# A change to a kernel

A Trainium2 kernel in raw Bass. Each change is traced through the code before it is run; then its result is given, and at the end why.

## The inputs

From the reference program:

~~~python
kernel_name = 'mk_sandwich_d2_jaxref_r8_6951f2'
~~~

The reference program's inputs, by name, type and shape:

~~~text
L0_attn_x: float32 [16, 512, 128]
L0_attn_A: float32 [128]
L0_attn_B: float32 [128, 128]
L0_attn_W: float32 [128, 128]
L0_attn_b: float32 [128]
L0_ffn_n1_w: float32 [128]
L0_ffn_n2_w: float32 [128]
L0_ffn_wq: float32 [128, 128]
L0_ffn_wk: float32 [128, 128]
L0_ffn_wv: float32 [128, 128]
L0_ffn_wo: float32 [128, 128]
L0_ffn_qn_w: float32 [8]
L0_ffn_kn_w: float32 [8]
L0_ffn_gate_w: float32 [4, 128]
L0_ffn_e0_up: float32 [256, 128]
L0_ffn_e0_down: float32 [128, 256]
L0_ffn_e1_w1: float32 [256, 128]
L0_ffn_e1_w2: float32 [256, 128]
L0_ffn_e1_down: float32 [128, 256]
L0_ffn_e2_l1: float32 [256, 128]
L0_ffn_e2_l2: float32 [256, 256]
L0_ffn_e2_l3: float32 [256, 256]
L0_ffn_e2_l4: float32 [128, 256]
L0_ffn_e3_down: float32 [128, 128]
L0_ffn_e3_up: float32 [256, 128]
L0_ffn_e3_out: float32 [128, 256]
L1_attn_Wa_w: float32 [32, 128]
L1_attn_Wa_b: float32 [32]
L1_attn_log_gamma: float32 []
L1_attn_WB_w: float32 [32, 128]
L1_attn_WB_b: float32 [32]
L1_attn_WC_w: float32 [128, 32]
L1_attn_WC_b: float32 [128]
L1_attn_D_skip: float32 [128]
L1_attn_ln_w: float32 [128]
L1_attn_ln_b: float32 [128]
L1_ffn_w_gate: int32 [384, 128]
L1_ffn_w_up: int32 [384, 128]
L1_ffn_w_down: int32 [128, 384]
~~~

## The kernel

This version passes the check below. Parts that the changes do not touch are left out, as marked.

~~~python
import math
from contextlib import ExitStack
import numpy as np
import concourse.bass as bass
from concourse import mybir
F32 = mybir.dt.float32
BF16 = mybir.dt.bfloat16
I32 = mybir.dt.int32
ALU = mybir.AluOpType
ACT = mybir.ActivationFunctionType
AX = mybir.AxisListType
P = 128
B, T, D = 16, 512, 128
NT = T // P
# ... lines 15 to 17 left out
HEADS, HD = 16, 8
PAIRS = HEADS // 2
# ... lines 20 to 22 left out
STATE = 32
FREQS = STATE // 2
SLOTS = 6
# ... lines 26 to 35 left out
def constant_table():
# ... lines 37 to 41 left out
    row = np.arange(P)
    same = (row[:, None] // 64 == row[None, :] // 64) & (row[:, None] % PAIRS == row[None, :] % PAIRS)
    put("headmean", same / HD)
    n, f = np.arange(STATE)[:, None], np.arange(FREQS)[None, :]
    turn = 2 * np.pi * ((n * f) % STATE) / STATE
# ... lines 47 to 52 left out
    for half in range(2):
        for j in range(4):
            rows, cols = slice(STATE * j, STATE * (j + 1)), slice(FREQS * (4 * half + j), FREQS * (4 * half + j + 1))
# ... lines 56 to 62 left out
    put("earlier", np.tile((e[None, :] < e[:, None]).astype(float).reshape(1, 16), (P, 1)))
    return c.astype(np.float32)
def pipeline(eng, depth, *stages, unroll=2):
    lead = -(-(depth + 1) // unroll) * unroll
    def peeled(step):
        for s, work in stages:
            if 0 <= step - s < B:
                work((step - s) // unroll, (step - s) % unroll)
    for step in range(lead):
        peeled(step)
    with eng.Fori(0, (B - lead) // unroll) as i:
        for n in range(unroll):
            for s, work in stages:
                p = (n - s) % unroll
                work(i + (lead + n - s - p) // unroll, p)
    for step in range(B, B + depth - 1):
        peeled(step)
def counted(n):
    return max(n, 0) if isinstance(n, int) else n
def in_twos(eng, first, second):
    first(0, 0)
    with eng.Fori(0, B // 2 - 1) as i:
# ... lines 85 to 88 left out
    last = B // 2 - 1
# ... lines 90 to 92 left out
def tiles(buf, b):
    return buf[:, bass.ds(b * NT, NT), :]
def per_tile(stat):
    return stat.unsqueeze(2).to_broadcast([P, NT, D])
def layer_stats(nc, dve, src, stats, moments):
    for t in range(NT):
        nc.vector.bn_stats(stats[:, t, :], src[:, t, :])
# ... lines 100 to 103 left out
def build(nc, io):
    with ExitStack() as whole:
        def sb(name, shape, dt=F32, ctx=whole):
            return ctx.enter_context(nc.sbuf_tensor(name, shape, dt))
# ... lines 108 to 110 left out
        ident = const[:, COLS["ident"][0]:COLS["ident"][1]]
        minus_half = sb("minus_half", [P, 16])
        bank = [whole.enter_context(nc.psum_tensor(f"bank{n}", [P, 512], F32)) for n in range(8)]
        stack = nc.dram_tensor("qk_parts", (B, 3, 2, P, T), BF16, kind="Internal").ap()
        values = nc.dram_tensor("v_ones", (B, P, NT * HEADS * (HD + 1)), F32, kind="Internal").ap()
        common = dict(scratch=(stack, values), nc=nc, io=io, X=X, XL=XL, const=const, ident=ident, minus_half=minus_half, bank=bank)
        for phase in PHASES:
            with ExitStack() as ctx:
                phase(ctx=ctx, sb=lambda name, shape, dt=F32, ctx=ctx: sb(name, shape, dt, ctx),
                      sem=lambda name, ctx=ctx: ctx.enter_context(nc.semaphore(name)), **common)
def const_part(const, name, rows=P):
    return const[0:rows, COLS[name][0]:COLS[name][1]]
def bcast_rows(ap, n=P):
    return ap.rearrange("(a n) -> a n", a=1).to_broadcast([n, ap.shape[0]])
def column(ap):
    return ap.rearrange("(n a) -> n a", a=1)
def first_layer(nc, io, X, XL, const, ident, minus_half, bank, ctx, sb, sem, scratch):
    BT, WT = sb("s1_BT", [P, P]), sb("s1_WT", [P, P])
    Acol, Arow = sb("s1_A", [P, 1]), sb("s1_Abc", [P, T])
# ... lines 130 to 134 left out
    xT, h = sb("s1_xT", [P, 2, T]), sb("s1_h", [P, 2, T])
    loaded, x_in = sem("s1_loaded"), [sem(f"s1_x{n}") for n in range(4)]
# ... lines 137 to 143 left out
    STAGES, PEELED = 5, 6
    with nc.Block() as block:
        @block.sync
        def _(sp):
            sp.dma_start(const[:, :], io["consts"][:, :]).then_inc(loaded, 16)
            for n in range(4):
                sp.dma_start(X[:, n * PIECE:(n + 1) * PIECE, :], x_dram[:, n * PIECE:(n + 1) * PIECE, :]).then_inc(x_in[n], 16)
                if n == 0:
                    sp.dma_start(BT[:, :], io["BT"][:, :]).then_inc(loaded, 16)
                    sp.dma_start(WT[:, :], io["WT"][:, :]).then_inc(loaded, 16)
                    sp.dma_start(Acol[:, :], column(io["A"])).then_inc(loaded, 16)
                    for t in range(NT):
                        sp.dma_start(bias[:, t * D:(t + 1) * D], io["b"].rearrange("(a f) -> a f", a=1)).then_inc(loaded, 16)
        @block.vector
        def _(dve):
            nc.vector.memset(ones[:, :], 1.0)
            nc.vector.memset(minus_half[:, :], -0.5).then_inc(filled, 1)
            dve.wait_ge(loaded, LOADS)
            nc.vector.tensor_copy(Arow[:, :], Acol[:, :].to_broadcast([P, T]))
            def x_stats(i, p):
                b = 2 * i + p
                if isinstance(b, int):
# ... lines 166 to 172 left out
            def normalise(i, p):
# ... lines 174 to 176 left out
                for t in range(NT):
                    last = nc.vector.tensor_scalar(xl[:, p, t, :], X[:, b * NT + t, :], moments[:, p, 0, t, 0:1],
                                                   rstd[:, p, 0, t:t + 1], ALU.subtract, ALU.mult)
# ... lines 180 to 192 left out
            def normalise_y(i, p):
# ... lines 194 to 196 left out
                for t in range(NT):
                    last = nc.vector.tensor_scalar(z[:, p, t, :], y_bank[p][:, t * P:(t + 1) * P], moments[:, p, 1, t, 0:1],
                                                   rstd[:, p, 1, t:t + 1], ALU.subtract, ALU.mult)
                last.then_inc(z_ready, 1)
                dve.drain()
            pipeline(dve, STAGES, (4, normalise_y), (0, x_stats), (1, normalise), (3, y_stats), (2, scan))
        @block.gpsimd
        def _(pool):
# ... lines 205 to 215 left out
            pipeline(pool, STAGES, (4, add), (0, invert_x), (3, invert_y))
        @block.scalar
        def _(act):
# ... lines 219 to 223 left out
            pipeline(act, STAGES, (1, copy_xT))
        @block.tensor
        def _(pe):
            pe.wait_ge(loaded, LOADS)
            pe.wait_ge(filled, 1)
            def turn(i, p):
# ... lines 230 to 232 left out
                for t in range(NT):
                    last = nc.tensor.transpose(xT_bank[p][:, t * P:(t + 1) * P], xl[:, p, t, :], ident)
                last.then_inc(turned, 1)
            def project(i, p):
# ... lines 237 to 247 left out
                                            start=False, stop=(t == NT - 1))
                last.then_inc(y_ready, 1)
            pipeline(pe, STAGES, (3, output), (2, project), (1, turn))
# ... lines 251 to 257 stand in the diff
    ve, rstd = sb("q_ve", [P, 2, 2, NT]), sb("q_rstd", [P, 2, 2, NT])
    h, hT = sb("q_h", [P, 2, NT, D]), sb("q_hT", [P, 2, T])
    sq, rroot, qn, rest = sb("q_sq", [P, 2, 2, T]), sb("q_rroot", [P, 2, 2, T]), sb("q_qn", [P, 2, 2, T]), sb("q_rest", [P, 2, 2, T])
    parts = sb("q_parts", [P, 2, 3, 2, T], BF16)
    v1 = sb("q_v1", [P, 2, NT, HEADS, HD + 1])
    loaded, filled = sem("q_loaded"), sem("q_filled")
# ... lines 264 to 270 left out
    stack, values = scratch
    with nc.Block() as block:
        @block.sync
        def _(sp):
            for dst, name in ((Wq, "WqT"), (Wk, "WkT"), (Wv, "WvT")):
                sp.dma_start(dst[:, :], io[name][:, :]).then_inc(loaded, 16)
            for n, name in enumerate(("n1_w", "qn_w", "kn_w")):
                sp.dma_start(cols[:, n:n + 1], column(io[name])).then_inc(loaded, 16)
            def store_v(i, p):
                b = 2 * i + p
                sp.wait_ge(v1_ready, b + 1)
                sp.dma_start(values[bass.ds(b, 1), :, :].rearrange("a p n -> (a p) n"),
                             v1[:, p, :, :, :].rearrange("p t h d -> p (t h d)")).then_inc(v_stored[p], 16)
            def store(i, p):
                b = 2 * i + p
# ... lines 286 to 292 stand in the diff
        def _(dve):
            nc.vector.memset(cols[:, 3:4], RMS_EPS)
            nc.vector.memset(v1[:, :, :, :, HD:HD + 1].rearrange("p a t h d -> p (a t h) d"), 1.0).then_inc(filled, 1)
            dve.wait_ge(loaded, 96)
            def x_stats(i, p):
# ... lines 298 to 302 left out
            def normalise(i, p):
# ... lines 304 to 306 left out
                for t in range(NT):
                    nc.vector.tensor_scalar(XL[:, b * NT + t, :], X[:, b * NT + t, :], moments[:, p, t, 0:1], rstd[:, p, 0, t:t + 1],
                                            ALU.subtract, ALU.mult)
                    last = nc.vector.tensor_scalar(h[:, p, t, :], X[:, b * NT + t, :], moments[:, p, t, 0:1], rstd[:, p, 1, t:t + 1],
                                                   ALU.subtract, ALU.mult)
                last.then_inc(h_ready, 1)
                dve.drain()
            def norm(i, p):
# ... lines 315 to 318 left out
                                               ALU.mult).then_inc(qn_ready, 1)
            def leave(i, p):
                b = 2 * i + p
# ... lines 322 to 328 stand in the diff
                pool.wait_ge(var1, 2 * i + p + 1)
                nc.gpsimd.tensor_tensor(rstd[:, p, :, :], ve[:, p, :, :], minus_half[:, 0:2 * NT].rearrange("p (a t) -> p a t", a=2),
                                        ALU.pow).then_inc(rstd1, 1)
            def low(i, p):
# ... lines 333 to 339 stand in the diff
            act.wait_ge(filled, 1)
            def copy_hT(i, p):
                b = 2 * i + p
# ... lines 343 to 345 left out
            def squares(i, p):
# ... lines 347 to 353 left out
                nc.scalar.activation(v1[:, p, :, :, 0:HD], v_bank[:, :].rearrange("p (t h d) -> p t h d", t=NT, h=HEADS),
                                     ACT.Copy).then_inc(v1_ready, 1)
            def roots(i, p):
# ... lines 357 to 363 left out
            def high(i, p):
                act.wait_ge(qn_ready, 2 * i + p + 1)
                act.wait_ge(stored[p], 16 * i)
                nc.scalar.activation(parts[:, p, 0, :, :], qn[:, p, :, :], ACT.Copy).then_inc(high_ready, 1)
# ... lines 368 to 374 stand in the diff
            def turn(i, p):
                b = 2 * i + p
                pe.wait_ge(h_ready, b + 1)
                pe.wait_ge(hT_ready, b)
                for t in range(NT):
                    last = nc.tensor.transpose(hT_bank[:, t * P:(t + 1) * P], h[:, p, t, :], ident)
                last.then_inc(turned, 1)
            def project(i, p):
# ... lines 383 to 391 left out
            def means(i, p):
                b = 2 * i + p
                pe.wait_ge(sq_ready, b + 1)
                pe.wait_ge(rroot_ready, b)
# ... lines 396 to 402 stand in the diff
GROUPS = HEADS // GROUP
SCORES = UNITS * GROUPS
LAST_OF_TILE = {max(k for k, u in enumerate(SCORE_UNITS) if u[0] == kt): kt for kt in range(NT)}
def order_of_work():
    for g in range(GROUPS):
        for k in range(UNITS):
# ... lines 409 to 414 left out
            if g and k == 8:
                yield "turn", g - 1, 0
# ... lines 417 to 420 left out
            if g == 2 and k == 6:
                yield "shift", 0, 0
    yield "values", 3, 2
    yield "values", 3, 3
    yield "turn", 3, 0
    yield "project", 0, 0
    yield "shift", 1, 0
def attention_layer(nc, io, X, XL, const, ident, minus_half, bank, ctx, sb, sem, scratch):
    stack, values = scratch
    Q, K = sb("a_Q", [P, 2, PAIRS, T], BF16), sb("a_K", [P, 2, 2, PAIRS, T], BF16)
    V = sb("a_V", [P, 2, NT, HEADS, HD + 1])
    Wo = sb("a_Wo", [P, WIDE])
    identb, maskb = sb("a_identb", [P, P], BF16), sb("a_maskb", [P, P], BF16)
# ... lines 434 to 444 stand in the diff
    max_ready, max_taken, nparts_ready, shift_turned = sem("a_max_ready"), sem("a_max_taken"), sem("a_nparts"), sem("a_shift_turned")
    shift_copied, shift_in = sem("a_shift_copied"), [sem("a_shift_in0"), sem("a_shift_in1")]
    pv_done, outT_ready, turned, ao_ready = sem("a_pv_done"), sem("a_outT_ready"), sem("a_turned"), sem("a_ao_ready")
    ao_turned, aoT_ready, wo_ready, wo_taken = sem("a_ao_turned"), sem("a_aoT_ready"), sem("a_wo_ready"), sem("a_wo_taken")
    pool_tick = sem("a_pool_tick")
    score_bank, max_bank, pv_bank, turn_bank, misc_bank = bank[0:3], bank[3:5], bank[5], bank[6], bank[7]
    SCALE = float(HD) ** -0.5
    n_pv = GROUPS * NT
    def stack_count(b, p):
        return ((b + p) // 2 + 1) * 192 if isinstance(b, int) else (b - p) * 96 + 192 * (p + 1)
    def v_count(b, p):
        return (b // 2 + 1) * 16 if isinstance(b, int) else (b - p) * 8 + 16
    def run(eng, step):
        for g in range(GROUPS):
            for k in range(UNITS):
                step("max", g, k, -1, 1)
            if g == 1:
                step("shift", 0, 0, -1, 1)
        step("shift", 1, 0, -1, 1)
        with eng.Fori(0, B // 2 - 1) as i:
            for p in range(2):
                for kind, g, k in order_of_work():
                    step(kind, g, k, 2 * i + p, p)
        for b in (B - 2, B - 1):
# ... lines 469 to 507 stand in the diff
                if kind == "score":
# ... lines 509 to 515 stand in the diff
                    for x, j in enumerate(heads):
                        h = GROUP * g + j
                        last = nc.tensor.matmul(score_bank[n % 3][:, x * wide:(x + 1) * wide], K[0:SHIFTED, p, h % 2, h // 2, kt * P:(kt + 1) * P],
                                                Q[0:SHIFTED, p, h // 2, kt * P:T], start=True, stop=True)
                    last.then_inc(score_ready, 1)
                if kind == "max":
                    n = g * UNITS + k
                    qt, heads = MAX_UNITS[k]
                    if k == 0 and g % 2 == 0:
                        pe.wait_ge(stacked[mp][g // 2], stack_count(b, p))
                    pe.wait_ge(max_taken, m * SCORES + max(n - 1, 0))
                    wide = P * (qt + 1)
                    for x, j in enumerate(heads):
                        h = GROUP * g + j
                        at = x * wide
                        nc.tensor.matmul(max_bank[n % 2][:, at:at + wide], Q[0:ROWS, mp, h // 2, qt * P:(qt + 1) * P],
                                         K[0:ROWS, mp, h % 2, h // 2, 0:wide], start=True, stop=False)
                        last = nc.tensor.matmul(max_bank[n % 2][:, at + wide - P:at + wide], identb[:, :], maskb[:, :],
                                                start=False, stop=True)
                    last.then_inc(max_ready, 1)
                if kind == "values":
# ... lines 537 to 542 left out
                    for j in range(GROUP):
                        last = nc.tensor.matmul(pv_bank[32 * j:32 * j + HD + 1, kt * P:T], V[:, p, kt, GROUP * g + j, :], E[kt][:, j, :],
                                                start=(kt == 0), stop=(kt == NT - 1))
                    last.then_inc(pv_done, 1)
                if kind == "turn":
# ... lines 548 to 552 left out
                    for t in range(NT):
                        last = nc.tensor.transpose(turn_bank[:, t * P:(t + 1) * P], outT[:, t * P:(t + 1) * P], ident)
                    last.then_inc(turned, 1)
                if kind == "project":
                    pe.wait_ge(ao_ready, (b + 1) * GROUPS)
                    for t in range(NT):
                        last = nc.tensor.transpose(turn_bank[:, t * P:(t + 1) * P], ao[:, t, :], ident)
                    last.then_inc(ao_turned, 1)
                    pe.wait_ge(aoT_ready, b + 1)
                    pe.wait_ge(shift_copied, 2 * m if isinstance(b, int) and m == B else 2 * m + 1)
# ... lines 563 to 566 left out
                if kind == "shift":
                    pe.wait_ge(nparts_ready, 2 * m + g + 1)
                    if g == 0:
                        pe.wait_ge(shift_copied, 2 * m)
                    elif isinstance(b, int) and b < 0:
                        pe.wait_ge(shift_copied, 1)
                    else:
                        pe.wait_ge(wo_taken, b + 1)
# ... lines 575 to 584 stand in the diff
                    n = g * UNITS + k
                    kt, heads = SCORE_UNITS[k]
                    act.wait_ge(score_ready, b * SCORES + n + 1)
                    if g:
                        act.wait_ge(pv_done, b * n_pv + (g - 1) * NT + kt + 1)
                    wide = T - P * kt
                    nc.scalar.activation(E[kt][:, heads[0]:heads[-1] + 1, :],
                                         score_bank[n % 3][:, 0:len(heads) * wide].rearrange("p (h q) -> p h q", q=wide),
                                         ACT.Exp, scale=SCALE).then_inc(exp_done, 1)
                if kind == "values" and k == NT - 1:
                    act.wait_ge(pv_done, b * n_pv + g * NT + NT)
                    act.wait_ge(turned, b * GROUPS + g)
                    nc.scalar.activation(outT[:, :], pv_bank[:, :], ACT.Copy).then_inc(outT_ready, 1)
                if kind == "project":
                    act.wait_ge(ao_turned, b + 1)
# ... lines 600 to 629 stand in the diff
                if kind == "max":
                    n = g * UNITS + k
                    qt, heads = MAX_UNITS[k]
                    dve.wait_ge(max_ready, m * SCORES + n + 1)
                    if k == 0:
                        dve.wait_ge(nparts_ready, 2 * m)
                    wide, h0, nh = P * (qt + 1), GROUP * g + heads[0], len(heads)
                    src = max_bank[n % 2][:, 0:nh * wide].rearrange("p (h q) -> p h q", q=wide)
# ... lines 638 to 641 left out
                    else:
                        dst = neg[:, qt, :, h0 // 2:h0 // 2 + 2].rearrange("p r a -> p a r")
                        src = src.rearrange("p (a r) q -> p a r q", r=2)
                    nc.vector.tensor_reduce(out=dst, in_=src, axis=AX.X, op=ALU.max, negate=True).then_inc(max_taken, 1)
                if kind == "turn":
                    dve.wait_ge(turned, b * GROUPS + g + 1)
                    o = turn_bank[:, :].rearrange("p (n c) -> p n c", c=32)
                    nc.vector.reciprocal(inv[:, :], o[:, :, HD])
                    dve.drain()
                    nc.vector.tensor_tensor(ao[:, :, 32 * g:32 * g + 32].rearrange("p t (j d) -> p t j d", d=HD),
                                            o[:, :, 0:HD].rearrange("p (t j) d -> p t j d", t=NT),
                                            inv[:, :].rearrange("p (t j) -> p t j", t=NT).unsqueeze(3).to_broadcast([P, NT, GROUP, HD]),
                                            ALU.mult).then_inc(ao_ready, 1)
                    dve.drain()
                if kind == "project":
                    dve.wait_ge(wo_ready, b + 1)
                    dst = XL[:, bass.ds(b * NT, NT), MASKED:D]
                    nc.vector.tensor_tensor(dst, misc_bank[:, 0:NT * WIDE].rearrange("p (t f) -> p t f", t=NT), dst, ALU.add).then_inc(wo_taken, 1)
# ... lines 660 to 666 stand in the diff
                    kt = LAST_OF_TILE[k]
                    pool.wait_ge(exp_done, b * SCORES + g * UNITS + k + 1)
                    pool.sem_inc(pool_tick, 1)
                    nc.gpsimd.affine_select(out=E[kt][:, :, 0:P], in_=E[kt][:, :, 0:P], compare_op=ALU.is_ge, fill=0.0, base=0,
                                            pattern=[[0, GROUP], [1, P]], channel_multiplier=-1).then_inc(kept, 1)
                if kind == "max" and g % 2 == 1 and k == UNITS - 1:
                    hf = g // 2
                    pool.wait_ge(max_taken, m * SCORES + (g + 1) * UNITS)
                    pool.wait_ge(shift_turned, 2 * m + hf)
                    pool.sem_inc(pool_tick, 1)
# ... lines 677 to 689 stand in the diff
HC2 = 2
MOE_ORDER = [("up", "e0u", "x", 1, 2), ("up", "e1a", "x", 1, 2), ("up", "e1b", "x", 1, 2), ("up", "e2a", "x", 1, 2),
             ("out", 0), ("up", "e3a", "x", 1, 1), ("up", "e2b", "G1", 2, 2), ("out", 1), ("up", "e3b", "G3", 1, 2),
# ... lines 693 to 695 left out
MOE_TO = {"e0u": "H0", "e1a": "S1", "e1b": "H1", "e2a": "G1", "e3a": "G3", "e2b": "G2", "e3b": "H3", "e2c": "G4"}
MOE_LAST = {0: "H0", 1: "H1", 2: "G4", 3: "H3"}
def expert_layer(nc, io, X, XL, const, ident, minus_half, bank, ctx, sb, sem, scratch):
    STAGES = 6
# ... lines 700 to 708 left out
    xfT = sb("e_xfT", [P, 2, T])
    hid = {name: sb(f"e_{name}", [P, 1 if name == "G3" else HC2, T]) for name in ("H0", "S1", "H1", "G1", "G2", "G3", "G4", "H3")}
    euler = sb("e_euler", [P, NT * EXPERTS])
    lg, part, pr, tv = (sb(f"e_{x}", [P, NT, EXPERTS]) for x in ("lg", "part", "pr", "tv"))
    top, cmp1, cmp2 = sb("e_top", [P, NT]), sb("e_cmp1", [P, NT, EXPERTS, EXPERTS]), sb("e_cmp2", [P, NT, EXPERTS, EXPERTS])
    wts = sb("e_wts", [P, NT, EXPERTS])
    loaded, filled = sem("e_loaded"), sem("e_filled")
# ... lines 716 to 724 left out
    def up_free(eng, n, b):
# ... lines 726 to 728 left out
        if name == "e1b":
            eng.wait_ge(mul_done, b + 1)
        else:
            eng.wait_ge(act_done, b * n_act + act_at[name] + 1)
    def made(eng, name, b):
        if name == "H1":
            eng.wait_ge(mul_done, b + 1)
        elif name != "x":
            src = [k for k, v in MOE_TO.items() if v == name][0]
            eng.wait_ge(act_done, b * n_act + act_at[src] + 1)
    with nc.Block() as block:
        @block.sync
        def _(sp):
            for name, w in W.items():
                sp.dma_start(w[:, :, :], io[name + "T"].rearrange("(c p) f -> p c f", p=P)).then_inc(loaded, 16)
            for e in range(EXPERTS):
                n = 1 if io[f"d{e}T"].shape[0] == P else 2
                sp.dma_start(down[:, e, 0:n, :], io[f"d{e}T"].rearrange("(c p) f -> p c f", p=P)).then_inc(loaded, 16)
            sp.dma_start(gate[:, :], io["gateT"][:, :]).then_inc(loaded, 16)
            sp.dma_start(n2w[:, :], column(io["n2_w"])).then_inc(loaded, 16)
        @block.tensor
        def _(pe):
            pe.wait_ge(loaded, LOADS)
            def turn(i, p):
# ... lines 753 to 755 left out
                for t in range(NT):
                    last = nc.tensor.transpose(xT_bank[:, t * P:(t + 1) * P], xf[:, p, t, :], ident)
# ... lines 758 to 766 left out
            def experts(i, p, steps):
                b = 2 * i + p
                for step in steps:
                    if step[0] == "up":
                        _, name, src, n_in, n_chunks = step
                        n = up_at[name]
                        up_free(pe, n, b)
                        made(pe, src, b)
                        for c in range(n_chunks):
                            for k in range(n_in):
                                rhs = xfT[:, p, :] if src == "x" else hid[src][:, k, :]
# ... lines 778 to 792 left out
            pipeline(pe, STAGES, (3, lambda i, p: experts(i, p, MOE_ORDER[:half])), (2, score),
                     (3, lambda i, p: experts(i, p, MOE_ORDER[half:])), (1, turn))
        @block.scalar
        def _(act):
            act.wait_ge(loaded, LOADS)
# ... lines 798 to 815 left out
            pipeline(act, STAGES, (3, functions), (1, copy_xfT))
        @block.gpsimd
        def _(pool):
# ... lines 819 to 823 left out
            def exponentials(i, p):
                pool.wait_ge(diff_ready, 2 * i + p + 1)
                nc.gpsimd.tensor_tensor(pr[:, :, :].rearrange("p t e -> p (t e)"), euler[:, :],
                                        part[:, :, :].rearrange("p t e -> p (t e)"), ALU.pow).then_inc(exp_ready, 1)
# ... lines 828 to 834 left out
            pipeline(pool, STAGES, (5, add), (0, invert_x), (2, exponentials), (4, invert_y))
        @block.vector
        def _(dve):
# ... lines 838 to 852 left out
            def differences(i, p):
# ... lines 854 to 857 left out
                nc.vector.tensor_scalar(part[:, :, :], raw, 0.0, -FMAX, ALU.min, ALU.max).then_inc(logits_taken, 1)
                dve.drain()
                nc.vector.tensor_tensor(lg[:, :, :], lg[:, :, :], part[:, :, :], ALU.add)
# ... lines 861 to 863 left out
                nc.vector.tensor_tensor(part[:, :, :], lg[:, :, :], top[:, :].unsqueeze(2).to_broadcast([P, NT, EXPERTS]),
                                        ALU.subtract).then_inc(diff_ready, 1)
                dve.drain()
            def weights(i, p):
# ... lines 868 to 872 left out
                nc.vector.tensor_tensor(pr[:, :, :], pr[:, :, :], top[:, :].unsqueeze(2).to_broadcast([P, NT, EXPERTS]), ALU.mult)
                dve.drain()
                full = [P, NT, EXPERTS, EXPERTS]
                mine, other = pr[:, :, :].unsqueeze(3).to_broadcast(full), pr[:, :, :].unsqueeze(2).to_broadcast(full)
# ... lines 877 to 879 left out
                nc.vector.tensor_tensor(cmp1[:, :, :, :], cmp1[:, :, :, :], earlier.unsqueeze(1).to_broadcast(full), ALU.mult)
# ... lines 881 to 893 left out
                nc.vector.tensor_tensor(wts[:, :, :], tv[:, :, :], top[:, :].unsqueeze(2).to_broadcast([P, NT, EXPERTS]), ALU.mult)
# ... lines 895 to 915 left out
            def normalise_y(i, p):
# ... lines 917 to 919 left out
                for t in range(NT):
                    last = nc.vector.tensor_scalar(z[:, p, t, :], XL[:, b * NT + t, :], moments2[:, p, t, 0:1], rstd[:, p, 1, t:t + 1],
                                                   ALU.subtract, ALU.mult)
                last.then_inc(z_ready, 1)
                dve.drain()
            pipeline(dve, STAGES, (3, weights), (3, multiply), (3, lambda i, p: combine(i, p, 0)), (5, normalise_y), (0, f_stats),
# ... lines 926 to 928 left out
CHUNKS = T // CHUNK
SETS = 2
def spectral_layer(nc, io, X, XL, const, ident, minus_half, bank, ctx, sb, sem, scratch):
# ... lines 932 to 936 left out
    xn, xnT = sb("s3_xn", [P, 2, NT, D]), sb("s3_xnT", [P, 2, T])
    a_in, u_in = sb("s3_a", [P, 4, T]), sb("s3_u", [P, 4, T])
    A = sb("s3_A", [P, 2, SETS, T])
    HP = sb("s3_HP", [P, 4, SETS * CHUNKS, CHUNK])
    squares, mag = sb("s3_squares", [P, 2, SETS, T]), sb("s3_mag", [P, SETS, T])
    An, Un, Hn, gn = (sb(f"s3_{x}", [8, SETS, T]) for x in ("An", "Un", "Hn", "gn"))
    two = sb("s3_two", [P, 1])
    by, ends = sb("s3_by", [P, 3, 4, SETS * CHUNKS]), sb("s3_ends", [P, 2, 4, SETS * CHUNKS])
    loaded, gamma_ready = sem("s3_loaded"), sem("s3_gamma")
# ... lines 946 to 949 left out
    with nc.Block() as block:
        @block.sync
        def _(sp):
            sp.dma_start(WaT[:, :], io["WaT"][:, :]).then_inc(loaded, 16)
            sp.dma_start(WBT[:, :], io["WBT"][:, :]).then_inc(loaded, 16)
            sp.dma_start(WCT[:, :], io["WCT4"][:, :]).then_inc(loaded, 16)
            for n, name in enumerate(("ln_w", "ln_b", "Wa_b4", "WB_b4")):
                sp.dma_start(cols[:, n:n + 1], column(io[name])).then_inc(loaded, 16)
            sp.dma_start(cols[:, 4:5], io["log_gamma"].rearrange("(a n) -> a n", a=1).to_broadcast([P, 1])).then_inc(loaded, 16)
            sp.dma_start(skip_w[:, :], bcast_rows(io["D_skip"])).then_inc(loaded, 16)
            for t in range(NT):
                sp.dma_start(out_b[:, t * D:(t + 1) * D], bcast_rows(io["WC_b"])).then_inc(loaded, 16)
        @block.vector
        def _(dve):
            dve.wait_ge(gamma_ready, 1)
            def x_stats(i, p):
# ... lines 966 to 971 left out
            def normalise(i, p):
# ... lines 973 to 975 left out
                for t in range(NT):
                    nc.vector.tensor_scalar(XL[:, b * NT + t, :], X[:, b * NT + t, :], moments[:, q, t, 0:1], rstd[:, q, 0, t:t + 1],
                                            ALU.subtract, ALU.mult)
                    last = nc.vector.tensor_scalar(xn[:, q, t, :], X[:, b * NT + t, :], moments[:, q, t, 0:1], rstd[:, q, 1, t:t + 1],
                                                   ALU.subtract, ALU.mult)
                last.then_inc(xn_ready, 1)
                dve.drain()
            def times_gamma(i, p):
# ... lines 984 to 990 stand in the diff
                q = p % 2
# ... lines 992 to 998 stand in the diff
            nc.scalar.activation(cols[:, 5:6], cols[:, 4:5], ACT.Sigmoid).then_inc(gamma_ready, 1)
            def copy_xnT(i, p):
                b = 4 * i + p
                act.wait_ge(turned, b + 1)
                act.wait_ge(au_ready, counted(b - 1))
                nc.scalar.activation(xnT[:, p % 2, :], xnT_bank[:, :], ACT.Identity, scale=cols[:, 0:1], bias=cols[:, 1:2]).then_inc(xnT_ready, 1)
            def take(i, p):
                if p == 3:
# ... lines 1007 to 1013 stand in the diff
            def turn(i, p):
                b = 4 * i + p
                pe.wait_ge(xn_ready, b + 1)
                pe.wait_ge(xnT_ready, b)
                for t in range(NT):
                    last = nc.tensor.transpose(xnT_bank[:, t * P:(t + 1) * P], xn[:, p % 2, t, :], ident)
                last.then_inc(turned, 1)
            def project(i, p):
                pe.wait_ge(xnT_ready, 4 * i + p + 1)
                pe.wait_ge(au_taken, i)
# ... lines 1024 to 1030 stand in the diff
    ny = const_part(const, "dft_ny")
    hp_h = HP[:, :, :, :].rearrange("p (c k) m s -> p c k (m s)", c=2)
    with nc.Block() as block:
        @block.tensor
        def _(pe):
            for n, (src, mat) in enumerate(((a_in, re), (a_in, im), (u_in, re), (u_in, im))):
                for s in range(SETS):
                    for half in range(2):
                        last = nc.tensor.matmul(bank[2 * n + s][:, :], mat[:, half * P:(half + 1) * P], src[:, 2 * s + half, :],
                                                start=(half == 0), stop=(half == 1))
                    last.then_inc(spec_ready, 1)
            for n, src in enumerate((a_in, u_in)):
                for s in range(SETS):
                    pe.wait_ge(spec_taken, 2 * n + s + 1)
                    for half in range(2):
                        last = nc.tensor.matmul(bank[2 * n + s][0:8, :], ny[:, half * 8:half * 8 + 8], src[:, 2 * s + half, :],
# ... lines 1047 to 1049 left out
        def _(act):
            for n in range(4):
                for s in range(SETS):
                    act.wait_ge(spec_ready, 2 * n + s + 1)
                    dst = A[:, n % 2, s, :] if n < 2 else hp_h[:, n % 2, 0, s * T:(s + 1) * T]
                    nc.scalar.activation(dst, bank[2 * n + s][:, :], ACT.Copy).then_inc(spec_taken, 1)
                if n == 1:
                    act.drain()
                    nc.scalar.activation(squares[:, :, :, :], A[:, :, :, :], ACT.Square).then_inc(squared, 1)
# ... lines 1059 to 1065 left out
            nc.scalar.activation(mag[:, :, :], squares[:, 0, :, :], ACT.Sqrt).then_inc(mag_ready, 1)
# ... lines 1067 to 1070 left out
        def _(dve):
# ... lines 1072 to 1075 left out
            nc.vector.tensor_tensor(squares[:, 0, :, :], squares[:, 0, :, :], squares[:, 1, :, :], ALU.add).then_inc(mag2_ready, 1)
# ... lines 1077 to 1090 left out
            def times(dst, left_re, left_im, right):
# ... lines 1092 to 1094 left out
                nc.vector.tensor_tensor(dst[2][:, 0:2], dst[0][:, 0:2], dst[1][:, 2:4], ALU.subtract)
# ... lines 1096 to 1100 left out
            for s in range(1, CHUNK):
                times((by_re, by_im, step), Am[:, 0, :, s].unsqueeze(1).to_broadcast([P, 4, M]),
                      Am[:, 1, :, s].unsqueeze(1).to_broadcast([P, 4, M]), HP[:, :, :, s - 1])
# ... lines 1104 to 1108 left out
            while d < CHUNKS:
# ... lines 1110 to 1112 left out
                for s in range(SETS):
                    w = [x[:, :, s, :] for x in v]
                    times(w, cur[:, 1, s, d:].unsqueeze(1).to_broadcast([P, 4, n]),
                          cur[:, 3, s, d:].unsqueeze(1).to_broadcast([P, 4, n]), cur[:, :, s, 0:n])
# ... lines 1117 to 1122 left out
            flat = squares[:, :, :, :].rearrange("p c s (k t) -> p c s k t", t=CHUNK)
# ... lines 1124 to 1126 left out
            for c in range(2):
                for half, (x, y) in enumerate(((1, 2 * c), (3, 2 - 2 * c))):
                    nc.vector.tensor_tensor(flat[:, half, :, 1:, :], hp5[:, x, :, 1:, :],
                                            carry[:, y, :, 0:n].unsqueeze(3).to_broadcast([P, SETS, n, CHUNK]), ALU.mult)
                dve.drain()
                nc.vector.tensor_tensor(flat[:, 0, :, 1:, :], flat[:, 0, :, 1:, :], flat[:, 1, :, 1:, :],
                                        ALU.subtract if c == 0 else ALU.add)
# ... lines 1134 to 1136 left out
    hT = sb("s3_hT", [P, 2, T])
# ... lines 1138 to 1143 left out
    with nc.Block() as block:
        @block.tensor
        def _(pe):
            def states(i, p):
                half = p // 4
                if p % 4 == 0:
                    lhs = slice(half * P, (half + 1) * P)
                    pe.wait_ge(h_taken, counted(2 * i + half - 1))
                    nc.tensor.matmul(h_bank[half][:, :], ire[:, lhs], hp_h[:, 0, 0, bass.ds(i * T, T)], start=True, stop=False)
                    nc.tensor.matmul(h_bank[half][:, :], iim[:, lhs], hp_h[:, 1, 0, bass.ds(i * T, T)], start=False, stop=False)
                    nc.tensor.matmul(h_bank[half][:, :], iny[:, lhs], Hn[:, i, :], start=False, stop=True).then_inc(h_ready, 1)
            def output(i, p):
# ... lines 1156 to 1158 left out
                rows = slice(STATE * j, STATE * (j + 1))
                row = slice(STATE * j, STATE * j + 1)
                nc.tensor.matmul(y_bank[p % 2][:, :], ones[row, :], out_b[row, :], start=True, stop=False)
                for t in range(NT):
                    last = nc.tensor.matmul(y_bank[p % 2][:, t * P:(t + 1) * P], hT[rows, half, t * P:(t + 1) * P], WCT[rows, :],
                                            start=False, stop=(t == NT - 1))
                last.then_inc(y_ready, 1)
            pipeline(pe, 4, (1, output), (0, states), unroll=8)
        @block.scalar
        def _(act):
            def take(i, p):
# ... lines 1170 to 1174 left out
            pipeline(act, 4, (0, take), unroll=8)
        @block.gpsimd
        def _(pool):
            def skips(i, p):
                b = 8 * i + p
                pool.wait_ge(y_taken, counted(b - 1))
                nc.gpsimd.tensor_tensor(skip[:, p % 2, :, :], tiles(XL, b), skip_w[:, :].unsqueeze(1).to_broadcast([P, NT, D]),
                                        ALU.mult).then_inc(skip_ready, 1)
            def invert(i, p):
# ... lines 1184 to 1189 left out
            pipeline(pool, 4, (0, skips), (2, invert), (3, add), unroll=8)
        @block.vector
        def _(dve):
# ... lines 1193 to 1202 left out
            def normalise_y(i, p):
# ... lines 1204 to 1206 left out
                for t in range(NT):
                    last = nc.vector.tensor_scalar(z[:, q, t, :], y[:, q, t, :], moments2[:, q, t, 0:1], rstd[:, q, 1, t:t + 1],
                                                   ALU.subtract, ALU.mult)
                last.then_inc(z_ready, 1)
                dve.drain()
            pipeline(dve, 4, (2, add_skip), (3, normalise_y), unroll=8)
def swiglu_layer(nc, io, X, XL, const, ident, minus_half, bank, ctx, sb, sem, scratch):
    HC = HIDDEN // P
    STAGES = 6
# ... lines 1216 to 1223 left out
    loaded, scaled = sem("s4_loaded"), sem("s4_scaled")
# ... lines 1225 to 1231 left out
    with nc.Block() as block:
        @block.sync
        def _(sp):
            sp.dma_start(raw[:, 0, :], io["w_gateT"][:, :]).then_inc(loaded, 16)
            sp.dma_start(raw[:, 1, :], io["w_upT"][:, :]).then_inc(loaded, 16)
            sp.dma_start(raw[:, 2, :].rearrange("p (c f) -> p c f", c=HC),
                         io["w_downT"].rearrange("(c p) f -> p c f", p=P)).then_inc(loaded, 16)
            with sp.Fori(0, B) as b:
                sp.wait_ge(added, b + 1)
                sp.dma_start(out_dram[:, bass.ds(b * NT, NT), :], tiles(X, b)).then_inc(stored, 16)
            sp.wait_ge(stored, 16 * B)
        @block.vector
        def _(dve):
            dve.wait_ge(loaded, 48)
# ... lines 1246 to 1250 left out
            def x_stats(i, p):
# ... lines 1252 to 1255 left out
            def normalise(i, p):
# ... lines 1257 to 1320 left out
        def _(pe):
            pe.wait_ge(scaled, 1)
            def turn(i, p):
# ... lines 1324 to 1354 left out
def load_only(nc, io, X, XL, const, ident, minus_half, bank, ctx, sb, sem, scratch):
# ... lines 1356 to 1365 left out
def store_only(nc, io, X, XL, const, ident, minus_half, bank, ctx, sb, sem, scratch):
# ... lines 1367 to 1410 left out
~~~

## The check

Each version is built for the chip and then run in the instruction-level simulator with its race detector on. The run must end, and the outputs must be finite and agree with the reference within bounds. A version can fail by a data race, a semaphore race, a deadlock, NaN or inf, wrong values, a read of memory that it has not written, or a refusal by the build. The simulator fills memory that was never written with NaN and refuses most reads of bytes that still belong to an earlier tile. The race detector takes semaphore waits and drains, with what follows from them, as order. Queue order serves between TensorE's matmuls and transposes, except in the row-tile case below; on another engine it does not order a compute instruction's write after an earlier compute instruction's read, whatever the distance. It also counts as data races, when nothing orders them, two engines on one PSUM bank and 32-partition quadrant, reads included; two matmuls from different row tiles of one tiling mode into one bank and quadrant; and two Pool instructions in which different Q7 cores both read or both write the same 16 partitions, the cores being counted from each operand's start partition. A wait on an engine's compute instruction covers its earlier compute instructions. Most reads of SBUF or PSUM bytes last written under another tensor's name are refused, padding included.

## Change 1, to the kernel above

~~~diff
--- before.py
+++ after.py
@@ -251,7 +251,7 @@
 ROWS = SLOTS * HD * 2
 SHIFTED = ROWS + 6
 def qkv_layer(nc, io, X, XL, const, ident, minus_half, bank, ctx, sb, sem, scratch):
-    STAGES = 6
+    STAGES = 7
     Wq, Wk, Wv = sb("q_Wq", [P, D]), sb("q_Wk", [P, D]), sb("q_Wv", [P, D])
     cols = sb("q_cols", [P, 4])
     stats, moments = sb("q_stats", [P, NT, 6]), sb("q_moments", [P, 2, NT, 2])
@@ -286,7 +286,7 @@
                 sp.wait_ge(low_ready, b + 1)
                 sp.dma_start(stack[bass.ds(b, 1), :, :, :, :].rearrange("a c k r n -> (a r) c k n"),
                              parts[:, p, :, :, :]).then_inc(stored[p], 16)
-            pipeline(sp, STAGES, (5, store), (3, store_v))
+            pipeline(sp, STAGES, (6, store), (4, store_v))
             for s in stored + v_stored:
                 sp.wait_ge(s, B // 2 * 16)
         @block.vector
@@ -322,7 +322,7 @@
                 dve.wait_ge(high_ready, b + 1)
                 dve.wait_ge(low_ready, counted(b - 1))
                 nc.vector.tensor_tensor(rest[:, p, :, :], qn[:, p, :, :], parts[:, p, 0, :, :], ALU.subtract).then_inc(rest_ready, 1)
-            pipeline(dve, STAGES, (1, normalise), (4, leave), (0, x_stats), (3, norm))
+            pipeline(dve, STAGES, (2, normalise), (4, norm), (0, x_stats), (5, leave))
         @block.gpsimd
         def _(pool):
             def invert(i, p):
@@ -333,7 +333,7 @@
                 b = 2 * i + p
                 pool.wait_ge(mid_ready, b + 1)
                 nc.gpsimd.tensor_tensor(parts[:, p, 2, :, :], rest[:, p, :, :], parts[:, p, 1, :, :], ALU.subtract).then_inc(low_ready, 1)
-            pipeline(pool, STAGES, (0, invert), (5, low))
+            pipeline(pool, STAGES, (6, low), (0, invert))
         @block.scalar
         def _(act):
             act.wait_ge(loaded, 96)
@@ -368,7 +368,7 @@
             def mid(i, p):
                 act.wait_ge(rest_ready, 2 * i + p + 1)
                 nc.scalar.activation(parts[:, p, 1, :, :], rest[:, p, :, :], ACT.Copy).then_inc(mid_ready, 1)
-            pipeline(act, STAGES, (5, mid), (4, high), (3, roots), (2, squares), (1, copy_hT))
+            pipeline(act, STAGES, (6, mid), (4, roots), (3, squares), (5, high), (2, copy_hT))
         @block.tensor
         def _(pe):
             pe.wait_ge(loaded, 96)
@@ -396,7 +396,7 @@
                 for n in range(2):
                     last = nc.tensor.matmul(mean_bank[n][:, :], headmean, sq[:, p, n, :], start=True, stop=True)
                 last.then_inc(mean_ready, 1)
-            pipeline(pe, STAGES, (3, means), (2, project), (1, turn))
+            pipeline(pe, STAGES, (4, means), (3, project), (2, turn))
 SCORE_UNITS = [(0, (h,)) for h in range(4)] + [(1, (h,)) for h in range(4)] + [(2, (0, 1)), (2, (2, 3)), (3, (0, 1, 2, 3))]
 MAX_UNITS = [(0, (0, 1, 2, 3)), (1, (0, 1)), (1, (2, 3))] + [(2, (h,)) for h in range(4)] + [(3, (h,)) for h in range(4)]
 UNITS = len(SCORE_UNITS)
@@ -434,11 +434,12 @@
     E = [sb(f"a_E{kt}", [P, GROUP, T - P * kt]) for kt in range(NT)]
     neg = sb("a_neg", [P, NT, 2, PAIRS])
     nb, nr = sb("a_nb", [P, 2, NT, 2, 4], BF16), sb("a_nr", [P, NT, 2, 4])
-    nparts = sb("a_nparts", [P, NT, 3, 2, 4])
+    nparts = sb("a_nparts", [P, NT, 2, 3, 4])
     shiftT = sb("a_shiftT", [24, T], BF16)
     outT, inv = sb("a_outT", [P, T]), sb("a_inv", [P, NT * GROUP])
     ao, aoT = sb("a_ao", [P, NT, D]), sb("a_aoT", [P, T])
-    loaded, prepared = sem("a_loaded"), sem("a_prepared")
+    loaded, prepared, ones_ready = sem("a_loaded"), sem("a_prepared"), sem("a_ones_ready")
+    zeroed, pool_zeroed = sem("a_zeroed"), sem("a_pool_zeroed")
     stacked = [[sem(f"a_stacked{p}{hf}") for hf in range(2)] for p in range(2)]
     v_in = [sem("a_v_in0"), sem("a_v_in1")]
     score_ready, exp_done, kept = sem("a_score_ready"), sem("a_exp_done"), sem("a_kept")
@@ -469,39 +470,61 @@
             for kind, g, k in order_of_work():
                 if b < B - 1 or kind not in ("max", "shift"):
                     step(kind, g, k, b, b % 2)
+    def shift_rows(ops, eng, p):
+        eng.drain()
+        ops.memset(K[ROWS:ROWS + 3, p, 0, :, :], 1.0)
+        ops.memset(K[ROWS:SHIFTED, p, 1, :, :], 1.0)
+        eng.drain()
+        return ops.memset(K[ROWS:ROWS + 3, p, 1, :, :], 0.0)
     with nc.Block() as block:
         @block.sync
         def _(sp):
             sp.dma_start(Wo[:, :], io["WoT"][:, :]).then_inc(loaded, 16)
-            sp.wait_ge(prepared, 3)
-            def load(b, p):
-                for hf in range(2):
-                    pairs = slice(4 * hf, 4 * hf + 4)
-                    if not (isinstance(b, int) and b < 2):
-                        sp.wait_ge(score_ready, (b - 2) * SCORES + (hf + 1) * SCORES // 2)
-                    for par in range(2):
-                        src = stack[bass.ds(b, 1), :, :, par * 64:par * 64 + 64, :].rearrange("a c k (d r) n -> (a c) k d r n", r=PAIRS)
-                        slot = 0
-                        for c in range(3):
-                            rows = slice((par * SLOTS + slot) * HD, (par * SLOTS + slot + 3 - c) * HD)
-                            sp.dma_start(Q[rows, p, pairs, :],
-                                         src[c:c + 1, 0, :, pairs, :].to_broadcast([3 - c, HD, 4, T])).then_inc(stacked[p][hf], 16)
-                            sp.dma_start(K[rows, p, par, pairs, :],
-                                         src[0:3 - c, 1, :, pairs, :]).then_inc(stacked[p][hf], 16)
-                            slot += 3 - c
+            def load(b, p, hf):
+                pairs = slice(4 * hf, 4 * hf + 4)
+                if not (isinstance(b, int) and b < 2):
+                    sp.wait_ge(score_ready, (b - 2) * SCORES + (hf + 1) * SCORES // 2)
+                for par in range(2):
+                    src = stack[bass.ds(b, 1), :, :, par * 64:par * 64 + 64, :].rearrange("a c k (d r) n -> (a c) k d r n", r=PAIRS)
+                    slot = 0
+                    for c in range(3):
+                        rows = slice((par * SLOTS + slot) * HD, (par * SLOTS + slot + 3 - c) * HD)
+                        sp.dma_start(Q[rows, p, pairs, :],
+                                     src[c:c + 1, 0, :, pairs, :].to_broadcast([3 - c, HD, 4, T])).then_inc(stacked[p][hf], 16)
+                        sp.dma_start(K[rows, p, par, pairs, :],
+                                     src[0:3 - c, 1, :, pairs, :]).then_inc(stacked[p][hf], 16)
+                        slot += 3 - c
+            def load_v(b, p):
                 if not (isinstance(b, int) and b < 2):
                     sp.wait_ge(pv_done, (b - 1) * n_pv)
                 sp.dma_start(V[:, p, :, :, :].rearrange("p t h d -> p (t h d)"),
                              values[bass.ds(b, 1), :, :].rearrange("a p n -> (a p) n")).then_inc(v_in[p], 16)
-            load(0, 0)
-            load(1, 1)
+            def shift(m, p, hf):
+                sp.wait_ge(shift_copied, 2 * m + hf + 1)
+                sp.dma_start(Q[ROWS:SHIFTED, p, 4 * hf:4 * hf + 4, :], shiftT[:, :]).then_inc(shift_in[hf], 16)
+            sp.wait_ge(zeroed, 1)
+            load(0, 0, 0)
+            load(0, 0, 1)
+            load_v(0, 0)
+            sp.wait_ge(pool_zeroed, 1)
+            load(1, 1, 0)
+            shift(0, 0, 0)
+            load(1, 1, 1)
+            load_v(1, 1)
+            shift(0, 0, 1)
             with sp.Fori(0, B // 2 - 1) as i:
                 for p in range(2):
-                    load(2 * i + p + 2, p)
+                    load(2 * i + p + 2, p, 0)
+                    shift(2 * i + p + 1, 1 - p, 0)
+                    shift(2 * i + p + 1, 1 - p, 1)
+                    load(2 * i + p + 2, p, 1)
+                    load_v(2 * i + p + 2, p)
+            shift(B - 1, 1, 0)
+            shift(B - 1, 1, 1)
         @block.tensor
         def _(pe):
             pe.wait_ge(loaded, 16)
-            pe.wait_ge(prepared, 5)
+            pe.wait_ge(prepared, 1)
             def step(kind, g, k, b, p):
                 m, mp = b + 1, 1 - p
                 im = (m - mp) // 2 if isinstance(m, int) else None
@@ -509,7 +532,7 @@
                     n = g * UNITS + k
                     kt, heads = SCORE_UNITS[k]
                     if k == 0 and g % 2 == 0:
-                        pe.wait_ge(shift_in[g // 2], (b + 1) * 96)
+                        pe.wait_ge(shift_in[g // 2], 16 * (b + 1))
                     if n >= 3:
                         pe.wait_ge(exp_done, b * SCORES + n - 2)
                     wide = T - P * kt
@@ -575,10 +598,11 @@
                     for t in range(NT):
                         last = nc.tensor.transpose(misc_bank[0:24, t * P:(t + 1) * P], nparts[:, t, :, :, :].rearrange("p a r c -> p (a r c)"), ident)
                     last.then_inc(shift_turned, 1)
+                    if isinstance(b, int) and b < 0 and g == 1:
+                        pe.wait_ge(ones_ready, 2)
             run(pe, step)
         @block.scalar
         def _(act):
-            act.wait_ge(prepared, 5)
             def step(kind, g, k, b, p):
                 m, mp = b + 1, 1 - p
                 if kind == "score":
@@ -600,30 +624,16 @@
                     nc.scalar.activation(aoT[:, :], turn_bank[:, :], ACT.Copy).then_inc(aoT_ready, 1)
                 if kind == "shift":
                     act.wait_ge(shift_turned, 2 * m + g + 1)
-                    act.wait_ge(shift_in[1 - g], m * 96 if g == 0 else (m + 1) * 96)
+                    act.wait_ge(shift_in[1 - g], 16 * m if g == 0 else 16 * (m + 1))
                     nc.scalar.activation(shiftT[:, :], misc_bank[0:24, :], ACT.Copy).then_inc(shift_copied, 1)
-                    act.wait_ge(shift_copied, 2 * m + g + 1)
-                    for part in range(3):
-                        for par in range(2):
-                            row = ROWS + 3 * par + part
-                            act.dma_start(Q[row:row + 1, mp, 4 * g:4 * g + 4, :],
-                                          shiftT[part * 8 + par * 4:part * 8 + par * 4 + 4, :]).then_inc(shift_in[g], 16)
             run(act, step)
         @block.vector
         def _(dve):
-            nc.vector.memset(K[:, :, :, :, :].bitcast(F32), 0.0)
-            nc.vector.memset(pv_bank[:, :], 0.0).then_inc(prepared, 1)
-            dve.drain()
-            for par in range(2):
-                heads = K[:, :, par, :, :]
-                if par == 0:
-                    nc.vector.memset(heads[ROWS:ROWS + 3], 1.0).then_inc(prepared, 1)
-                else:
-                    nc.vector.memset(heads[ROWS:ROWS + 6], 1.0)
-                    dve.drain()
-                    nc.vector.memset(heads[ROWS:ROWS + 3], 0.0).then_inc(prepared, 1)
-            nc.vector.tensor_copy(identb[:, :], ident).then_inc(prepared, 1)
+            nc.vector.memset(K[:, 0, :, :, :].bitcast(F32), 0.0).then_inc(zeroed, 1)
+            nc.vector.memset(pv_bank[:, :], 0.0)
+            nc.vector.tensor_copy(identb[:, :], ident)
             nc.vector.tensor_copy(maskb[:, :], const_part(const, "mask")).then_inc(prepared, 1)
+            shift_rows(nc.vector, dve, 0).then_inc(ones_ready, 1)
             dve.drain()
             def step(kind, g, k, b, p):
                 m = b + 1
@@ -660,7 +670,8 @@
             run(dve, step)
         @block.gpsimd
         def _(pool):
-            pool.wait_ge(prepared, 5)
+            nc.gpsimd.memset(K[:, 1, :, :, :].bitcast(F32), 0.0).then_inc(pool_zeroed, 1)
+            shift_rows(nc.gpsimd, pool, 1).then_inc(ones_ready, 1)
             def step(kind, g, k, b, p):
                 m = b + 1
                 if kind == "score" and k in LAST_OF_TILE:
@@ -677,13 +688,13 @@
                     src = neg[:, :, :, 4 * hf:4 * hf + 4]
                     nc.gpsimd.tensor_copy(nb[:, 0, :, :, :], src)
                     pool.drain()
-                    nc.gpsimd.tensor_copy(nparts[:, :, 0, :, :], nb[:, 0, :, :, :])
+                    nc.gpsimd.tensor_copy(nparts[:, :, :, 0, :], nb[:, 0, :, :, :])
                     nc.gpsimd.tensor_tensor(nr[:, :, :, :], src, nb[:, 0, :, :, :], ALU.subtract)
                     pool.drain()
                     nc.gpsimd.tensor_copy(nb[:, 1, :, :, :], nr[:, :, :, :])
                     pool.drain()
-                    nc.gpsimd.tensor_copy(nparts[:, :, 1, :, :], nb[:, 1, :, :, :])
-                    nc.gpsimd.tensor_tensor(nparts[:, :, 2, :, :], nr[:, :, :, :], nb[:, 1, :, :, :], ALU.subtract).then_inc(nparts_ready, 1)
+                    nc.gpsimd.tensor_copy(nparts[:, :, :, 1, :], nb[:, 1, :, :, :])
+                    nc.gpsimd.tensor_tensor(nparts[:, :, :, 2, :], nr[:, :, :, :], nb[:, 1, :, :, :], ALU.subtract).then_inc(nparts_ready, 1)
                     pool.drain()
             run(pool, step)
 EXPERTS = 4
@@ -984,7 +995,7 @@
                 if p == 3:
                     dve.wait_ge(au_taken, i + 1)
                     nc.vector.tensor_scalar(a_in[:, i, :], a_in[:, i, :], cols[:, 5:6], None, ALU.mult)
-            pipeline(dve, 4, (1, normalise), (0, x_stats), (3, times_gamma), unroll=4)
+            pipeline(dve, 5, (2, normalise), (0, x_stats), (4, times_gamma), unroll=4)
         @block.gpsimd
         def _(pool):
             def invert(i, p):
@@ -992,7 +1003,7 @@
                 pool.wait_ge(var1, 4 * i + p + 1)
                 nc.gpsimd.tensor_tensor(rstd[:, q, :, :], ve[:, q, :, :], minus_half[:, 0:2 * NT].rearrange("p (a t) -> p a t", a=2),
                                         ALU.pow).then_inc(rstd1, 1)
-            pipeline(pool, 4, (0, invert), unroll=4)
+            pipeline(pool, 5, (0, invert), unroll=4)
         @block.scalar
         def _(act):
             act.wait_ge(loaded, LOADS)
@@ -1007,7 +1018,7 @@
                     act.wait_ge(au_ready, 4 * i + 4)
                     nc.scalar.activation(u_in[:, i, :], u_bank[:, :], ACT.Identity, bias=cols[:, 3:4])
                     nc.scalar.activation(a_in[:, i, :], a_bank[:, :], ACT.Tanh, bias=cols[:, 2:3]).then_inc(au_taken, 1)
-            pipeline(act, 4, (2, take), (1, copy_xnT), unroll=4)
+            pipeline(act, 5, (3, take), (2, copy_xnT), unroll=4)
         @block.tensor
         def _(pe):
             pe.wait_ge(loaded, LOADS)
@@ -1024,7 +1035,7 @@
                 rows = slice(STATE * p, STATE * (p + 1))
                 nc.tensor.matmul(a_bank[rows, :], WaT[:, :], xnT[:, p % 2, :], start=True, stop=True)
                 nc.tensor.matmul(u_bank[rows, :], WBT[:, :], xnT[:, p % 2, :], start=True, stop=True).then_inc(au_ready, 1)
-            pipeline(pe, 4, (2, project), (1, turn), unroll=4)
+            pipeline(pe, 5, (3, project), (2, turn), unroll=4)
     spec_ready, spec_taken, squared, mag2_ready = sem("s3_spec_ready"), sem("s3_spec_taken"), sem("s3_squared"), sem("s3_mag2")
     mag_ready, clamped, gate_ready = sem("s3_mag_ready"), sem("s3_clamped"), sem("s3_gate")
     re, im = const_part(const, "dft_re"), const_part(const, "dft_im")
~~~

### Trace

1. Hunks in order.
- qkv: `STAGES` 6→7; every stage after `x_stats`/`invert` moves one step later; the list order changes on DVE, Pool and ACT.
- attention: `nparts` becomes `[P, NT, 2, 3, 4]`; new semaphores `ones_ready`, `zeroed`, `pool_zeroed`.
- New `shift_rows` writes `K[96:102]` (ROWS = 6·8·2 = 96, SHIFTED = 102).
- SP: `load` split per half, `load_v` separate, one `shift` DMA replaces six ACT DMAs.
- PE: `prepared` 5→1, `shift_in` counts 96→16, new `ones_ready` wait.
- ACT: loses `prepared`, its DMAs and its own `shift_copied` wait.
- DVE zeroes `K[:, 0]`, Pool zeroes `K[:, 1]`; Pool loses `prepared` and indexes `nparts` anew.
- spectral: depth 4→5, later stages +1.

2. `pipeline` coverage. qkv: lead = ceil(8/2)·2 = 8, loop over steps 8..15, tail 16..21; stage 6 reaches batch 15 at step 21. Spectral: lead = ceil(6/4)·4 = 8 (also 8 before), tail 16..19; stage 4 ends at step 19 with batch 15. All batches are covered.

3. qkv DVE at step t: `normalise(t-2)`, `norm(t-4)`, `x_stats(t)`, `leave(t-5)`. Does `x_stats(t)` overwrite `moments[:, p]` under `normalise(t-2)`, which has the same parity? `normalise` comes first and ends with `dve.drain()`, so the read is finished. Pool `invert(t)` writes `rstd[:, p]` after `var1 ≥ t+1`, raised in `x_stats(t)`, hence after that drain. `ve[:, p]`, read by `invert(t-2)`, is rewritten after `normalise(t-2)` consumed that result; its `rstd1` wait is in lines left out. `norm(b+2)` rewrites `qn[:, p]` at step b+6, `leave(b)` read it at b+5; the drain in `normalise(b+4)` lies between up to step 17. At steps 18 and 19 no `normalise` runs; before the change the same gap fell at steps 17 and 18 for `norm(14)` and `norm(15)`, where `normalise(15)` ran at step 16 ahead of `leave(12)`, so the unseen waits of `norm` already carried both cases. No new exposure.

4. qkv deadlock? ACT at t: `mid(t-6)`, `roots(t-4)`, `squares(t-3)`, `high(t-5)`, `copy_hT(t-2)`. `mid` needs `leave(t-6)` of step t-1. `high(t-5)` needs `norm(t-5)` of step t-1 and `stored[p] ≥ 16i`, batch t-7 stored at step t-1. `norm(t-4)` follows `roots(t-4)`, which follows PE's first item `means(t-4)`. `leave(t-5)` needs `high(t-5)` and `low_ready ≥ t-6`, that is `low(t-7)` of step t-1. Pool runs `low(t-6)` (needs `mid`, ACT's first item), then `invert(t)`. `high` now follows `squares`, whose waits are left out; the printed waits form no cycle.

5. Spectral. DVE: `normalise(t-2)`, `x_stats(t)`, `times_gamma(t-4)`; the same drain protects `moments[:, q]`. `times_gamma(3)` at step 7 waits `au_taken ≥ 1` from `take(3)` at step 6. PE `project(4)` at step 7 waits for the same value. Offsets among later stages are unchanged.

6. K preparation. `load(0,0,·)` writes `K[0:96, 0]` after `zeroed`; `load(1,1,·)` writes `K[0:96, 1]` after `pool_zeroed`. `shift_rows` touches rows 96..101 only, disjoint from the DMAs, and its first `eng.drain()` orders it after the big memset. The two 1.0 memsets write different `par` columns; the 0.0 overwrite follows a drain. Result: par 0 has ones in 96..98, par 1 in 99..101, as before. PE reads these rows only in "score", after `ones_ready ≥ 2` at the end of the prologue; both increments are needed to reach 2. "max" reads `K[0:96]` behind `stacked`, whose DMAs follow the zeroing. Operands are SBUF, start partition 96.

7. Pool cores. The Trainium skill, GPSIMD Engine Reference, warns that consecutive Pool instructions are no barrier between Q7 cores. The big memset starts at partition 0, so physical partitions 96..111 fall to core 6; the `shift_rows` memsets start at 96, so counted from the start they fall to core 0. Is that pair ordered? `eng.drain()` stands between them, and the check takes drains as order. The three small memsets share start 96 and core 0. The first later Pool work starts after a wait on `max_taken`, but does that order it after the last memset? In the prologue PE waits `ones_ready` only after the second shift, so not through PE. Those copies write `nb` from partition 0: partitions 96..111 by core 6, while the undrained `memset(K[96:99, 1, 1], 0.0)` wrote partitions 96..98 by core 0. No `pool.drain()` follows `shift_rows` on Pool, unlike on DVE.

8. Following step 7. The Pool sequence is: memset 0.0 with `then_inc(ones_ready)`, `wait_ge(max_taken, 2·UNITS = 22)`, `wait_ge(shift_turned, 0)`, `sem_inc(pool_tick)`, `tensor_copy(nb[:, 0], src)`. `max_taken` derives from DVE, PE, `prepared` and `stacked[0][0]`. Those DMAs follow `zeroed` alone. No chain passes through Pool's last memset. The check counts two Pool instructions in which different cores both write the same 16 partitions as a race, with no condition on shared bytes in its wording. Here core 0 writes group 96..111 in the memset and core 6 writes it in the copy, unordered. Before the change Pool issued no instruction with a start other than partition 0 in the printed attention code, so this pairing is new.

9. Shift layout. `nparts` flattens as par·12 + part·4 + pair, giving 24 rows of `shiftT`. The destination `Q[96:102, p, 4 pairs, T]` walks row·4 + pair with row = 3·par + part, the same order; 24·512 = 6·4·512 elements. Whether the builder accepts the unequal shapes is not shown; the removed DMA paired `[1,4,T]` with `[4,T]`.

10. Shift ordering. `shift(m,·,hf)` waits `shift_copied ≥ 2m+hf+1`. ACT rewrites `shiftT` after `shift_in[1-g]` reaches 16m or 16(m+1), the preceding DMA. Earlier score reads of `Q[96:102, mp]` from batch m-2 precede the transposes of shift m on PE. One DMA is in flight per semaphore.

11. SP order. Prologue: `shift(0,0,0)` needs "max" groups 0 and 1 of m=0, on `stacked[0][0]`. Trip i=0, p=0: `load(2,0,0)` waits `score_ready ≥ 22` of batch 0; `shift(1,1,0)` is produced at g=2 of batch 0; `shift(1,1,1)` at its end; then `load(2,0,1)` (≥ 44) and `load_v(2)` (`pv_done ≥ 16`). Batch 0 needs none of the later loads; `stacked[0][1]` for m=2 is needed at g=2 of batch 1, and nothing of batch 1 precedes it on SP. The last trip shifts m=14 and loads 15; the tail shifts m=15. Per half 12 DMAs give 192, matching `stack_count`. No deadlock.

12. Removed `prepared` waits. ACT reads `pv_bank` only after `pv_done`; PE's wait on `prepared ≥ 1` covers the earlier `pv_bank` memset and `identb` copy on DVE. Pool's first reads sit behind `max_taken` or `exp_done`.

13. Weighing. Counts, layouts and pipelines close. The open fault is step 8: Pool's last memset from partition 96 is neither drained nor waited on before the `nb` copy from partition 0, present on every schedule if the detector applies the core rule across tensors. Behind it rank a refusal of the shift DMA and unseen qkv waits. The forecast is a data race.

Verdict before the run: it fails with a data race (chance of passing: 42 in 100).

### Result

The version failed with a data race.

~~~text
RaceCondition: Serialization hazard (Pool instruction with Q7 core 0 writing SBUF partitions 96-111 then Pool instruction with Q7 core 6 writing SBUF partitions 96-111): the earlier instruction is Pool instruction #89 and engine Pool is only synchronized with Pool instructions through #88 when the current instruction issues; two Q7 cores both reading, or both writing, the same 16 SBUF partitions at the same time can corrupt data and hang the Pool engine (seen on trn2 hardware). Make the Pool engine wait for the earlier instruction's completion before it issues the current one.
Earlier instruction:
I-5907 :  PL Memset out=[dt.bfloat16@a_K_set+1585152:[[16384, 3], [1, 4096]]] mode=Const constant=0  update:S[a_ones_ready]++1
Current instruction:
I-5911 :  PL TensorCopy out=[dt.bfloat16@a_nb_set:[[64, 128], [1, 32]]] in=[dt.float32@a_neg_set:[[64, 128], [8, 8], [1, 4]]] 
~~~

## Trying a fix

Step 8 found this fault. Pool instruction #89 is I-5907, the 0.0 memset that raises `a_ones_ready`, with Q7 core 0 on partitions 96-111; I-5911 is the `a_nb_set` copy with core 6 there. Pool is synchronized only through #88. A `pool.drain()` after `shift_rows` must supply the missing order.

~~~diff
--- before.py
+++ after.py
@@ -673,4 +673,5 @@
             nc.gpsimd.memset(K[:, 1, :, :, :].bitcast(F32), 0.0).then_inc(pool_zeroed, 1)
             shift_rows(nc.gpsimd, pool, 1).then_inc(ones_ready, 1)
+            pool.drain()
             def step(kind, g, k, b, p):
                 m = b + 1
~~~

The drain completes the last memset before any instruction of `run(pool, step)`, just as DVE already does. The two 1.0 memsets share start partition 96 and stand before the inner drain, so no core pair remains open there. It adds no count and waits on no other engine. What remains is a fault that the first one hid, such as the wider shift DMA or the order of `shiftT` reuse; the shapes passed the build, so a pass is likely. Chance of passing: 85 in 100.

The patched version passed the check.

The run confirms that the added `pool.drain()` cures the fault; the patched version was not run on a chip. The drain orders the last `shift_rows` memset before everything that Pool does in `run(pool, step)`. The rest of the change stays, though no run tested its other hunks one by one. The printed code shows no second place to mend: apart from the `shift_rows` memsets, no printed Pool operand starts at a partition other than 0.

## Why change 1 failed

The deciding rule comes from the check and the message: Q7 cores are counted from each operand's start partition, so two Pool instructions that both write, or both read, the same 16 partitions can do so with different cores, even on different tensors, and then need a drain or a wait between them.

In the kernel before the change VectorE ran these memsets, and Pool waited on `prepared` ≥ 5 before its first instruction.

The message reports corruption and hangs seen on trn2. The kernel was not run on a chip.

The trace in hindsight. Steps 7 and 8 decided it, and they hold.

Step 13's doubt, whether the core rule applies across tensors, is settled by the message. The second-ranked suspects, the single shift DMA of step 9 and the qkv reordering, stand unchanged in the patched version, so neither fails the check.

Steps 3 and 4 rested on left-out waits of `normalise`, `norm` and `squares`; step 3 closed its tail by comparison with the earlier kernel.

To carry over. When instructions move onto Pool with an operand that starts at a partition other than 0, check that a drain or a wait on their semaphore stands between them and any later Pool instruction in which a different core writes the 16 partitions that they write, or reads the 16 that they read, whatever the tensor. A helper that drains before its final instruction leaves that instruction unordered.
